# Projection prologue unrolled per batch with staging in the probability ring, and head 0's score pass moved into setup

A Trainium2 kernel in raw Bass, reviewed for correctness before it was run.

## The reference

~~~python
import numpy as np
import jax
import jax.numpy as jnp
def _softmax(x, axis=-1):
    return jax.nn.softmax(x, axis=axis)
def _gelu(x):
    return jax.nn.gelu(x, approximate=True)
def _silu(x):
    return jax.nn.silu(x)
def _sigmoid(x):
    return jax.nn.sigmoid(x)
def _layernorm(x, axis=-1, eps=1e-05):
    m = jnp.mean(x, axis=axis, keepdims=True)
    v = jnp.var(x, axis=axis, keepdims=True)
    return (x - m) / jnp.sqrt(v + eps)
def _scatter_add(tgt, idx, src, axis=0):
    return tgt.at[idx].add(src)
def _segment_sum(src, seg, n):
    return jax.ops.segment_sum(src, seg, n)
kernel_name = 'mk_seq_postln_d1_jaxref_r8_cc7ee3'
def setup_inputs(seed: int=0):
    np.random.seed(seed)
    _w = jnp.asarray
    def _L0_attn_setup():
        import jax, jax.numpy as jnp
        import numpy as np
        EMBED_DIM = 128
        NUM_HEADS = 16
        HEAD_DIM = EMBED_DIM // NUM_HEADS
        WL_CHANNELS = 16
        BATCH = 1
        SEQ = 128
        KERR = 2.7e-18 * 1000000.0
        SCALE = 1.0 / np.sqrt(HEAD_DIM)
        W_INIT = 0.02
        key = jax.random.key(seed)
        ks = jax.random.split(key, 7)
        x = jax.random.normal(ks[0], (BATCH, SEQ, EMBED_DIM), dtype=jnp.float32)
        Wq = jax.random.normal(ks[1], (EMBED_DIM, EMBED_DIM), dtype=jnp.float32) * W_INIT
        Wk = jax.random.normal(ks[2], (EMBED_DIM, EMBED_DIM), dtype=jnp.float32) * W_INIT
        Wv = jax.random.normal(ks[3], (EMBED_DIM, EMBED_DIM), dtype=jnp.float32) * W_INIT
        Wo = jax.random.normal(ks[4], (EMBED_DIM, EMBED_DIM), dtype=jnp.float32) * W_INIT
        bq = jnp.zeros((EMBED_DIM,), jnp.float32)
        bk = jnp.zeros((EMBED_DIM,), jnp.float32)
        bv = jnp.zeros((EMBED_DIM,), jnp.float32)
        bo = jnp.zeros((EMBED_DIM,), jnp.float32)
        phase_modulators = jax.random.normal(ks[5], (WL_CHANNELS, NUM_HEADS), dtype=jnp.float32)
        interference_weights = jnp.ones((WL_CHANNELS,), jnp.float32)
        return {'x': x, 'Wq': Wq, 'bq': bq, 'Wk': Wk, 'bk': bk, 'Wv': Wv, 'bv': bv, 'Wo': Wo, 'bo': bo, 'phase_modulators': phase_modulators, 'interference_weights': interference_weights}
    _L0_attn_in = _L0_attn_setup()
    def _L0_ffn_setup():
        import jax, jax.numpy as jnp
        import numpy as np
        TOP_K = 2
        key = jax.random.key(seed)
        ks = jax.random.split(key, 5)
        B, T, D, F, E = (2, 256, 128, 512, 8)
        x = jax.random.normal(ks[0], (B, T, D), dtype=jnp.float32)
        router_w = jax.random.normal(ks[1], (D, E + 1), dtype=jnp.float32) * 0.02
        router_b = jax.random.normal(ks[2], (E + 1,), dtype=jnp.float32) * 0.02
        w1 = jax.random.normal(ks[3], (E, D, F), dtype=jnp.float32) * 0.02
        w2 = jax.random.normal(ks[4], (E, F, D), dtype=jnp.float32) * 0.02
        return {'x': x, 'router_w': router_w, 'router_b': router_b, 'w1': w1, 'w2': w2}
    _L0_ffn_in = _L0_ffn_setup()
    _d = {'L0_attn_x': _L0_attn_in['x'], 'L0_attn_Wq': _L0_attn_in['Wq'], 'L0_attn_bq': _L0_attn_in['bq'], 'L0_attn_Wk': _L0_attn_in['Wk'], 'L0_attn_bk': _L0_attn_in['bk'], 'L0_attn_Wv': _L0_attn_in['Wv'], 'L0_attn_bv': _L0_attn_in['bv'], 'L0_attn_Wo': _L0_attn_in['Wo'], 'L0_attn_bo': _L0_attn_in['bo'], 'L0_attn_phase_modulators': _L0_attn_in['phase_modulators'], 'L0_attn_interference_weights': _L0_attn_in['interference_weights'], 'L0_ffn_router_w': _L0_ffn_in['router_w'], 'L0_ffn_router_b': _L0_ffn_in['router_b'], 'L0_ffn_w1': _L0_ffn_in['w1'], 'L0_ffn_w2': _L0_ffn_in['w2']}
    _x0 = _d['L0_attn_x']
    _d['L0_attn_x'] = jax.random.normal(jax.random.fold_in(jax.random.key(seed), 1), (4, 1024, 128), dtype=_x0.dtype)
    del _x0
    return _d
def reference(L0_attn_x, L0_attn_Wq, L0_attn_bq, L0_attn_Wk, L0_attn_bk, L0_attn_Wv, L0_attn_bv, L0_attn_Wo, L0_attn_bo, L0_attn_phase_modulators, L0_attn_interference_weights, L0_ffn_router_w, L0_ffn_router_b, L0_ffn_w1, L0_ffn_w2):
    def _L0_attn_ref(x, Wq, bq, Wk, bk, Wv, bv, Wo, bo, phase_modulators, interference_weights):
        import jax, jax.numpy as jnp
        import numpy as np
        EMBED_DIM = 128
        NUM_HEADS = 16
        HEAD_DIM = EMBED_DIM // NUM_HEADS
        WL_CHANNELS = 16
        BATCH = 1
        SEQ = 128
        KERR = 2.7e-18 * 1000000.0
        SCALE = 1.0 / np.sqrt(HEAD_DIM)
        W_INIT = 0.02
        B, S, E = x.shape
        H, D = (NUM_HEADS, HEAD_DIM)
        def proj(W, b):
            y = jnp.einsum('bse,ef->bsf', x, W) + b
            return y.reshape(B, S, H, D).transpose(0, 2, 1, 3)
        Q = proj(Wq, bq)
        K = proj(Wk, bk)
        V = proj(Wv, bv)
        cos_pm = jnp.cos(phase_modulators)
        def wl_step(acc, wl):
            cpm, iw = wl
            m = cpm[None, :, None, None]
            Qw = Q * m
            Kw = K * m
            scores = jnp.einsum('bhqd,bhkd->bhqk', Qw, Kw) * SCALE
            scores = scores * jnp.cos(KERR * scores * scores)
            attn = jax.nn.softmax(scores, axis=-1)
            out = jnp.einsum('bhqk,bhkd->bhqd', attn, V)
            return (acc + out * iw, None)
        acc0 = jnp.zeros((B, H, S, D), x.dtype)
        acc, _ = jax.lax.scan(wl_step, acc0, (cos_pm, interference_weights))
        combined = acc / WL_CHANNELS
        combined = combined.transpose(0, 2, 1, 3).reshape(B, S, E)
        return jnp.einsum('bse,ef->bsf', combined, Wo) + bo
    def _L0_ffn_ref(x, router_w, router_b, w1, w2):
        import jax, jax.numpy as jnp
        import numpy as np
        TOP_K = 2
        E = w1.shape[0]
        logits = x @ router_w + router_b
        probs = jax.nn.softmax(logits, axis=-1)
        top_v, top_i = jax.lax.top_k(probs, TOP_K)
        gates = jnp.sum(jax.nn.one_hot(top_i, E + 1, dtype=x.dtype) * top_v[..., None], axis=-2)
        h = jax.nn.gelu(jnp.einsum('btd,edf->ebtf', x, w1), approximate=False)
        y = jnp.einsum('ebtf,efd->ebtd', h, w2)
        out = jnp.einsum('bte,ebtd->btd', gates[..., :E], y) + gates[..., E:] * x
        return out
    x = L0_attn_x
    x = _layernorm(x + _L0_attn_ref(x, L0_attn_Wq, L0_attn_bq, L0_attn_Wk, L0_attn_bk, L0_attn_Wv, L0_attn_bv, L0_attn_Wo, L0_attn_bo, L0_attn_phase_modulators, L0_attn_interference_weights), axis=-1)
    x = _layernorm(x + _L0_ffn_ref(x, L0_ffn_router_w, L0_ffn_router_b, L0_ffn_w1, L0_ffn_w2), axis=-1)
    return x
_drawn_inputs = setup_inputs
def setup_inputs(seed=0):
    import zlib
    import numpy as np
    out = dict(_drawn_inputs(seed))
    spreads = {'L0_attn_bq': (0.0, 0.8),
     'L0_attn_bk': (0.0, 0.8),
     'L0_attn_bv': (0.0, 0.375),
     'L0_attn_bo': (0.0, 0.1),
     'L0_attn_interference_weights': (1.0, 0.6)}
    factors = {'L0_attn_Wq': 8.0,
     'L0_attn_Wk': 8.0,
     'L0_attn_Wv': 8.0,
     'L0_attn_Wo': 2.925,
     'L0_attn_phase_modulators': 8.0,
     'L0_ffn_router_w': 6.429,
     'L0_ffn_router_b': 8.0,
     'L0_ffn_w1': 5.623,
     'L0_ffn_w2': 5.541}
    for name, (base, spread) in spreads.items():
        noise = np.random.default_rng([zlib.crc32(name.encode()), seed]).standard_normal(out[name].shape)
        drawn = base * np.exp(spread * noise) if base else spread * noise
        out[name] = jnp.asarray(drawn.astype(out[name].dtype))
    for name, factor in factors.items():
        out[name] = (out[name] * factor).astype(out[name].dtype)
    return out
~~~

## The kernel before

This version passed the check below.

Parts that the change does not touch are left out, as marked.

~~~python
from contextlib import ExitStack
import numpy as np
import concourse.bass as bass
from concourse import mybir
FP32 = mybir.dt.float32
I32 = mybir.dt.int32
ALU = mybir.AluOpType
ACT = mybir.ActivationFunctionType
AX = mybir.AxisListType
TENSOR_ONLY = (mybir.EngineType.PE,)
VECTOR_ONLY = (mybir.EngineType.DVE,)
P = 128
B, S, E = 4, 1024, 128
H, D, W = 16, 8, 16
NE, F, NR = 8, 512, 9
KT = S // P
HALF = 512
NH = B * H
VC = 32
G = 4
QG = S // G
NCH = 2 * W
CK = KT // 2
SLOTS = 4
GT = 4
NG = B * S // (GT * P)
FC = F // P
TAIL = KT // GT
WC = NE * F // 4
PAIRS = NH // 2
FIRST_PAIR = H // 2
SCALE = 1.0 / np.sqrt(D)
KERR = 2.7e-18 * 1000000.0
EPS = 1e-5
SAFE_SCORE = 9000.0
SAFE_PRODUCT = SAFE_SCORE / (SCALE * D)
MAGIC = 1.5 * 2.0 ** 23
TWO_PI = (6.28125, 0.0019352436065673828, 6.357301884918343e-08)
PI = 3.1415925
RSQRT_SEED = float(0x5F3759DF)
# ... lines 41 to 43 left out
EXPONENT, MANTISSA, ONE = 0x7F800000, 0x007FFFFF, 0x3F800000
LOWEST = -(2.0 ** 30)
VSTEPS = 7
START = 1
ROWS = 9
GROUPS = 4
ROW_USE = KT
USES = 2 * KT + 1
QK_LOADS = 16 * 2 * GROUPS
def build(nc, x, wq, bq, wk, bk, wv, bv, wo, bo, pm, iw, rw, rb, w1, w2, out):
    q_dram = nc.dram_tensor("q_scratch", (NH, ROWS, S), FP32, kind="Internal").ap()
    k_dram = nc.dram_tensor("k_scratch", (NH, ROWS, S), FP32, kind="Internal").ap()
    v_dram = nc.dram_tensor("v_scratch", (B, P, KT, E), FP32, kind="Internal").ap()
    att_dram = nc.dram_tensor("att_scratch", (B * S // P, P, E), FP32, kind="Internal").ap()
# ... lines 58 to 60 left out
    with ctx:
        def sb(name, shape, dt=FP32):
            return ctx.enter_context(nc.sbuf_tensor(name, shape, dt))
        def ps(name, shape):
            return ctx.enter_context(nc.psum_tensor(name, shape, FP32))
        def sem(name):
            return ctx.enter_context(nc.semaphore(name))
# ... lines 68 to 115 left out
        flag_ready = sem("flag_ready")
        block = ctx.enter_context(nc.Block())
        def apart(engine):
            engine.nop(nofuse=True)
        scale_step = sem("scale_step")
        sine_ready = sem("sine_ready")
        x_loaded = sem("x_loaded")
        xT_ready, xT_made = sem("xT_ready"), sem("xT_made")
        q_mm, k_mm, v_mm = sem("q_mm"), sem("k_mm"), sem("v_mm")
        q_made, k_made, v_made = sem("q_made"), sem("k_made"), sem("v_made")
        peak_made = sem("peak_made")
        qkv_stored = sem("qkv_stored")
        peak_rows, peak_step = sem("peak_rows"), sem("peak_step")
        xa = scores[:, 0, 0, :].rearrange("p (t e) -> p t e", e=E)
        xT = scores[:, 0, 1, :]
        wq_sb, wk_sb, wv_sb, bv_sb = (scores[:, 0, 2, i * E:(i + 1) * E] for i in range(4))
        trig = scales_log2
        CONST_DMAS = 12
        def sync_setup(sp):
            def everywhere(ap, n):
                return ap.rearrange("(o n) -> o n", o=1).to_broadcast([P, n])
            loads = [(wq_sb[:, :], wq), (wk_sb[:, :], wk), (wv_sb[:, :], wv), (wo_sb[:, :], wo),
                     (bq_sb[:, :], bq.rearrange("(p o) -> p o", o=1)),
                     (bk_sb[:, :], bk.rearrange("(p o) -> p o", o=1)),
                     (bv_sb[:, :], everywhere(bv, E)), (bo_sb[:, :], everywhere(bo, E)),
                     (rw_sb[:, :], rw), (rb_sb[:, :], everywhere(rb, NR)),
                     (pm_sb[:, :], everywhere(pm.rearrange("w h -> (w h)"), W * H)),
                     (wl_weight[:, :], everywhere(iw, W))]
            for dst, src in loads:
                sp.dma_start(dst, src).then_inc(consts_loaded, 16)
            sp.wait_ge(edges_made, 2)
            sp.dma_start(q_dram[:, D, :], numer[0:NH, :, :].rearrange("p a s -> p (a s)")).then_inc(edges_stored, 16)
            sp.dma_start(k_dram[:, D, :], vprobs[0:NH, 0, :]).then_inc(edges_stored, 16)
            with sp.Fori(0, B) as b:
                sp.wait_ge(xT_ready, b + START)
                sp.dma_start(xa, x_tiles[bass.ds(b * KT, KT)].rearrange("t p e -> p t e")).then_inc(x_loaded, 16)
                sp.wait_ge(q_made, b + 1 + START)
                sp.dma_start(q_dram[bass.ds(b * H, H), 0:D, :], qt[:, :]).then_inc(qkv_stored, 16)
                sp.wait_ge(k_made, b + 1 + START)
                sp.dma_start(k_dram[bass.ds(b * H, H), 0:D, :], kt_[:, :]).then_inc(qkv_stored, 16)
                sp.wait_ge(v_made, b + 1 + START)
                sp.dma_start(v_dram[bass.ds(b, 1)].rearrange("o p t e -> p (o t) e"), vv[:, :, :]).then_inc(qkv_stored, 16)
        def pool_setup(pool):
            for started in (xT_ready, q_made, k_made, v_mm, v_made, peak_made, qkv_stored, probs_ready, tr_full,
                            tr_read, att_made, att_stored, gen_scores, gen_tr, ff_x1, ff_gelu, ff_expert,
                            ff_added, ff_stored, tile_x1_made, tile_parts, tile_added, tile_out_free):
                pool.sem_inc(started, START)
            nc.gpsimd.memset(numer[0:NH, :, :], 0.0).then_inc(edges_made, 1)
            nc.gpsimd.memset(vprobs[0:NH, 0, :], 1.0).then_inc(edges_made, 1)
            nc.gpsimd.memset(ident[:, :], 1.0)
            nc.gpsimd.memset(row_select[:, :], 1.0)
            nc.gpsimd.memset(headmask[:, :], 1.0)
            for e in range(NR):
                nc.gpsimd.memset(rank[:, e:e + 1], float(NR - e))
            nc.gpsimd.memset(vh[:, :, :, :], 0.0).then_inc(mask_zeroed, 1)
            pool.wait_ge(mask_zeroed, 1)
            nc.gpsimd.memset(vh[:, :, :, D:D + 1], 1.0)
            nc.gpsimd.memset(vlast[:, :, :, :], 0.0).then_inc(mask_zeroed, 1)
            pool.wait_ge(mask_zeroed, 2)
            nc.gpsimd.memset(vlast[:, :, 0, D:D + 1], EXP2_BASE)
# ... lines 176 to 180 left out
            nc.gpsimd.affine_select(out=headmask[:, :], in_=headmask[:, :], compare_op=ALU.is_ge, fill=0.0,
                                    base=0, pattern=[[-D, H]], channel_multiplier=1).then_inc(mask_zeroed, 1)
            pool.wait_ge(mask_zeroed, 3)
            nc.gpsimd.affine_select(out=headmask[:, :], in_=headmask[:, :], compare_op=ALU.is_ge, fill=0.0,
                                    base=D - 1, pattern=[[D, H]], channel_multiplier=-1).then_inc(consts_made, 1)
        def scalar_setup(act):
            act.wait_ge(scale_step, 5)
            nc.scalar.activation(trig[:, :], trig[:, :], ACT.Sin, scale=0.5).then_inc(sine_ready, 1)
            act.wait_ge(consts_loaded, 16 * CONST_DMAS)
            act.preload_act_table(ACT.Exp)
            with act.Fori(0, B) as b:
                act.wait_ge(q_mm, b + 1)
                act.wait_ge(qkv_stored, 48 * b + START)
                act.wait_ge(peak_made, b + START)
                nc.scalar.activation(qt[:, :], sc[:, 1, :], ACT.Identity, bias=bq_sb[:, 0:1]).then_inc(q_made, 1)
                act.wait_ge(k_mm, b + 1)
                nc.scalar.activation(kt_[:, :], sc[:, 0, :], ACT.Identity, bias=bk_sb[:, 0:1]).then_inc(k_made, 1)
        def tensor_setup(pe):
            pe.wait_ge(consts_made, 1)
            pe.wait_ge(consts_loaded, 16 * CONST_DMAS)
            with pe.Fori(0, B) as b:
                pe.wait_ge(x_loaded, 16 * (b + 1))
                pe.wait_ge(k_made, b + START)
                for t in range(KT):
                    last = nc.tensor.transpose(sc[:, 0, t * P:(t + 1) * P], xa[:, t, :], ident[:, :])
                last.then_inc(xT_ready, 1)
                pe.wait_ge(xT_made, b + 1)
                pe.wait_ge(q_made, b + START)
                for half in range(2):
                    cols = slice(half * HALF, (half + 1) * HALF)
                    last = nc.tensor.matmul(sc[:, 1, cols], wq_sb[:, :], xT[:, cols], start=True, stop=True)
                last.then_inc(q_mm, 1)
                for half in range(2):
                    cols = slice(half * HALF, (half + 1) * HALF)
                    last = nc.tensor.matmul(sc[:, 0, cols], wk_sb[:, :], xT[:, cols], start=True, stop=True)
                last.then_inc(k_mm, 1)
                pe.wait_ge(v_made, b + START)
                for t in range(KT):
                    last = nc.tensor.matmul(tr[:, t // 4, (t % 4) * P:(t % 4 + 1) * P], xT[:, t * P:(t + 1) * P],
                                            wv_sb[:, :], start=True, stop=True)
                last.then_inc(v_mm, 1)
            pe.wait_ge(peak_step, 1)
            for i in range(2):
                last = nc.tensor.matmul(pv[0:1, 0, i * P:(i + 1) * P], peak[:, i:i + 1], ident[:, :],
                                        start=True, stop=True)
            last.then_inc(peak_rows, 1)
        def vector_setup(dve):
            dve.wait_ge(consts_made, 1)
            nc.vector.tensor_reduce(row_sign[:, :], row_select[:, :], axis=AX.X, op=ALU.max, negate=True)
            dve.wait_ge(consts_loaded, 16 * CONST_DMAS)
            whole = vpower[:, 0, 0:W * H]
            nc.vector.tensor_scalar(wl_wide[:, :, :, :], wl_weight[:, :].rearrange("p (a o w) -> p a o w", o=1, w=2).to_broadcast([P, W // 2, 8, 2]),
                                    1.0 / W, None, ALU.mult)
# ... lines 234 to 246 left out
            nc.vector.tensor_tensor(pm_sb[:, :], trig[:, :], trig[:, :], ALU.mult).then_inc(scale_step, 1)
            dve.wait_ge(scale_step, 8)
            nc.vector.tensor_scalar(scales[:, :], pm_sb[:, :], SCALE, None, ALU.mult).then_inc(scale_step, 1)
            nc.vector.tensor_scalar(scales_log2[:, :], pm_sb[:, :], SCALE * LOG2E * 2.0 ** 23, None, ALU.mult).then_inc(scale_step, 1)
            dve.wait_ge(scale_step, 10)
            nc.vector.tensor_scalar(wl_weight[:, :], wl_weight[:, :], 1.0 / W, None, ALU.mult)
            with dve.Fori(0, B) as b:
                dve.wait_ge(xT_ready, b + 1 + START)
                dve.wait_ge(v_mm, b + START)
                nc.vector.tensor_copy(xT, sc[:, 0, :]).then_inc(xT_made, 1)
                dve.wait_ge(v_mm, b + 1 + START)
                dve.wait_ge(qkv_stored, 48 * b + START)
                nc.vector.tensor_tensor(vv[:, :, :], tr[:, :, :].rearrange("p a (t e) -> p (a t) e", e=E),
                                        bv_sb[:, :].rearrange("p (o e) -> p o e", o=1).to_broadcast([P, KT, E]),
                                        ALU.add).then_inc(v_made, 1)
                dve.wait_ge(q_made, b + 1 + START)
                nc.vector.tensor_reduce(peak[:, bass.ds(b, 1)], qt[:, :], axis=AX.X, op=ALU.max,
                                        apply_absolute_value=True)
                dve.wait_ge(k_made, b + 1 + START)
                nc.vector.tensor_reduce(peak[:, bass.ds(b + B, 1)], kt_[:, :], axis=AX.X, op=ALU.max,
                                        apply_absolute_value=True).then_inc(peak_made, 1)
            dve.wait_ge(peak_made, B + START)
            nc.vector.tensor_reduce(recip[:, 0:2], peak[:, :].rearrange("p (i b) -> p i b", b=B), axis=AX.X, op=ALU.max).then_inc(peak_made, 1)
            dve.wait_ge(peak_made, B + 1 + START)
            nc.vector.tensor_copy(peak[:, 0:2], recip[:, 0:2]).then_inc(peak_step, 1)
            dve.wait_ge(peak_rows, 1)
            nc.vector.tensor_reduce(peak_row[:, :], pv[0:1, 0, 0:2 * P].rearrange("p (i q) -> p i q", q=P), axis=AX.X,
                                    op=ALU.max).then_inc(peak_step, 1)
            dve.wait_ge(peak_step, 2)
            nc.vector.tensor_tensor(product[:, :], peak_row[:, 0:1], peak_row[:, 1:2], ALU.mult).then_inc(peak_step, 1)
            dve.wait_ge(peak_step, 3)
            nc.vector.tensor_scalar(flag[:, :], product[:, :], SAFE_PRODUCT, None, ALU.is_lt).then_inc(flag_ready, 1)
        def stepper(dve, signal, base, counted):
            def then(ins):
                ins.then_inc(signal, 1)
                counted[0] += 1
                dve.wait_ge(signal, base + counted[0])
            return then
        def over_tiles(row, nt):
# ... lines 286 to 335 left out
        att_made, att_stored = sem("att_made"), sem("att_stored")
        def load_head(sp, m):
            for g in range(GROUPS):
                rows = slice(g * (P // GROUPS), g * (P // GROUPS) + ROWS)
                sp.dma_start(head_q[rows, :], q_dram[bass.ds(m, 1)].rearrange("o r s -> (o r) s")).then_inc(qk_loaded, 16)
                sp.dma_start(head_k[rows, :], k_dram[bass.ds(m, 1)].rearrange("o r s -> (o r) s")).then_inc(qk_loaded, 16)
        def load_batch(sp, b):
            sp.dma_start(qt[:, :], q_dram[bass.ds(b * H, H), 0:D, :]).then_inc(qk_loaded, 16)
            sp.dma_start(kt_[:, :], k_dram[bass.ds(b * H, H), 0:D, :]).then_inc(qk_loaded, 16)
        def load_v(sp, b):
            sp.dma_start(vv[:, :, :], v_dram[bass.ds(b, 1)].rearrange("o p t e -> p (o t) e")).then_inc(v_loaded, 16)
        def store_att(sp, b):
            for qh in range(2):
# ... lines 349 to 363 left out
        tile_hidden, tile_hidden_copied = sem("tile_hidden"), sem("tile_hidden_copied")
        tile_parts = sem("tile_parts")
        tile_gelu, tile_added = sem("tile_gelu"), sem("tile_added")
        tile_step, tile_done, tile_stored, tile_out_free = (
            sem("tile_step"), sem("tile_done"), sem("tile_stored"), sem("tile_out_free"))
        def sync_main(sp):
            sp.wait_ge(edges_stored, 32)
            load_head(sp, 0)
            load_v(sp, 0)
            with sp.Fori(1, H + 1) as m:
                sp.wait_ge(sc_full, USES * m)
                load_head(sp, m)
            sp.wait_ge(vh_ready, H)
            load_v(sp, 1)
            sp.wait_ge(sc_full, USES * (H + 1))
            load_head(sp, H + 1)
            w1_cols, w2_cols = w1.rearrange("d e f -> d (e f)"), w2.rearrange("p e c d -> p (e c d)")
            def load_weights(sp, cols, k):
                sp.dma_start(tile_w[:, k % 2, :], cols[:, k * WC:(k + 1) * WC]).then_inc(tile_weights[k % 2], 16)
            def tile_loads(i, ahead, values=None):
                sp.wait_ge(tile_x1_made, i + START)
                sp.dma_start(tile_x[:, :], x_tiles[bass.ds(i, 1)].rearrange("o p e -> p (o e)")).then_inc(tile_in, 16)
                sp.dma_start(tile_att[:, :], att_dram[bass.ds(i, 1)].rearrange("o p e -> p (o e)")).then_inc(tile_in, 16)
                sp.wait_ge(tile_parts, 4 * i + START)
                load_weights(sp, w1_cols, 0)
                load_weights(sp, w1_cols, 1)
                if ahead:
                    m = 2 * (i + FIRST_PAIR) + 2
                    sp.wait_ge(sc_full, USES * m)
                    load_head(sp, m)
                if values is not None:
# ... lines 395 to 399 left out
                if ahead:
                    sp.wait_ge(sc_full, USES * (m + 1))
                    load_head(sp, m + 1)
                for k in range(2):
# ... lines 404 to 415 left out
        def put_values(pool, n, values, buf):
            nc.gpsimd.tensor_copy(vh[:, buf, :, 0:D], values).then_inc(vh_copied, 1)
            pool.wait_ge(vh_copied, n + 1)
            apart(pool)
# ... lines 420 to 422 left out
        def copy_values(pool, n, buf):
            pool.wait_ge(v_loaded, 16 * (n // H + 1))
            pool.wait_ge(slot_free, NCH * (n - 1) + SLOTS)
            put_values(pool, n, vv[:, :, bass.ds((n % H) * D, D)], buf)
        def pool_main(pool):
            pool.sem_inc(slot_free, SLOTS)
            pool.wait_ge(v_loaded, 16)
            put_values(pool, 0, vv[:, :, 0:D], 0)
            put_values(pool, 1, vv[:, :, D:2 * D], 1)
# ... lines 432 to 435 left out
            def store_tile(i, last=False):
# ... lines 437 to 439 left out
                pool.wait_ge(tile_done, i + 1)
                pool.dma_start(out_tiles[bass.ds(i, 1)].rearrange("o p e -> p (o e)"), tile_out[:, :]).then_inc(tile_stored, 16)
                pool.wait_ge(tile_stored, 16 * (i + 1))
                pool.sem_inc(tile_out_free, 1)
            with pool.Fori(0, PAIRS - FIRST_PAIR - 1) as i:
                store_tile(i)
            store_tile(PAIRS - FIRST_PAIR - 1, True)
        def scalar_main(act):
            act.preload_act_table(ACT.Exp)
            scale_bits = scales[0:1, :].bitcast(I32)
            scale = [act.alloc_register(f"scale_{w2}") for w2 in range(2)]
            def quads(n, first, last):
                with act.Fori(first, last) as quad:
                    for i in range(8):
                        pair, half, w2 = i // 4, (i // 2) % 2, i % 2
                        w, chunk = 4 * quad + 2 * pair + w2, NCH * n + 8 * quad + i
                        if i in (0, 2):
                            act.wait_ge(sc_free, USES * n + ROW_USE + 1 + CK * (half + 1))
                        if half == 0:
                            act.reg_load(scale[w2], scale_bits[:, bass.ds(w * H + n % H, 1)])
# ... lines 460 to 462 left out
                        nc.scalar.activation(ring[:, i % SLOTS, 0:cols],
                                             scores[:, bass.ds(n % 2, 1), half * CK:(half + 1) * CK, :].rearrange("p o k s -> p (o k s)")[:, 0:cols],
                                             ACT.Exp, scale=scale[w2]).then_inc(probs_ready, 1)
            with act.Fori(0, H) as n:
                quads(n, 0, 4)
# ... lines 468 to 477 left out
        def slot_of(use):
            return sc[:, use % 2, :]
        def max_tile(pe, m, t, slot_read=None):
            if t == 0:
                pe.wait_ge(qk_loaded, QK_LOADS * (m + 1))
            if t >= 2:
                pe.wait_ge(sc_free, USES * m + t - 1)
            elif t == 0 and not (isinstance(m, int) and m == 0):
                pe.wait_ge(sc_free, USES * m)
            if slot_read is not None:
                pe.wait_ge(*slot_read)
# ... lines 489 to 493 left out
            last.then_inc(sc_full, 1)
        def broadcast_rowmax(pe, m):
            pe.wait_ge(sc_free, USES * m + KT)
            for t in range(KT):
                last = nc.tensor.matmul(slot_of(ROW_USE)[:, t * P:(t + 1) * P], rowmax[:, t:t + 1].to_broadcast([P, P]),
                                        ident[:, :], start=True, stop=True)
            last.then_inc(sc_full, 1)
        def shifted_tile(pe, m, k):
            use = ROW_USE + 1 + k
            pe.wait_ge(sc_free, USES * m + max(use - 1, ROW_USE + 1))
            for half in range(2):
                first = (2 * (k % 2) + half) * (P // GROUPS)
# ... lines 506 to 508 left out
            last.then_inc(sc_full, 1)
        def weigh_values(pe, n, buf, pair, half):
            if pair == 0 and half == 0:
                pe.wait_ge(vh_ready, n + 1)
# ... lines 513 to 553 left out
        def tile_slice(pe, i, m, k):
            pe.wait_ge(tile_weights[k % 2], 64 * i + 16 * (k // 2 + 1))
            if k == 0:
                pe.wait_ge(sc_free, USES * (m + 1))
            elif k >= 2:
                pe.wait_ge(tile_hidden_copied, 4 * i + k - 1)
# ... lines 560 to 562 left out
        def tile_part_two(pe, i, m, wi):
            pe.wait_ge(tile_weights[wi % 2], 64 * i + 32 + 16 * (wi // 2 + 1))
            if wi == 0:
                pe.wait_ge(tile_gelu, i + 1)
                pe.wait_ge(sc_free, USES * (m + 1))
            for e in (2 * wi, 2 * wi + 1):
                for c in range(FC):
# ... lines 570 to 572 left out
            last.then_inc(tile_parts, 1)
        def head_products(pe, n, tile_no=None, part=0, more=True):
            buf = 1 if part == 2 else 0
            for quad in range(4):
# ... lines 577 to 610 left out
                    if tile_no is not None and part == 2 and 10 <= at < 14:
                        tile_part_two(pe, tile_no, n + 1 if more else n, at - 10)
            if part == 1 and tile_no is not None:
                pe.wait_ge(tile_logits_made, tile_no + 1)
            transpose_numer(pe, n, 3)
        def tensor_main(pe):
            for t in range(KT):
                max_tile(pe, 0, t)
            broadcast_rowmax(pe, 0)
            for k in range(KT):
                shifted_tile(pe, 0, k)
            with nc.Fori(0, FIRST_PAIR, engines=TENSOR_ONLY, hint_back_edge=True) as i:
                head_products(pe, 2 * i, part=1)
                head_products(pe, 2 * i + 1, part=2)
            with nc.Fori(0, PAIRS - FIRST_PAIR - 1, engines=TENSOR_ONLY, hint_back_edge=True) as i:
                n = 2 * (i + FIRST_PAIR)
                head_products(pe, n, i, 1)
                head_products(pe, n + 1, i, 2)
            head_products(pe, NH - 2, PAIRS - FIRST_PAIR - 1, 1)
            head_products(pe, NH - 1, PAIRS - FIRST_PAIR - 1, 2, more=False)
        def reduce_max(dve, m, t):
            dve.wait_ge(sc_full, USES * m + t + 1)
            nc.vector.tensor_reduce(rowmax[:, t:t + 1], sc[:, t % 2, :], axis=AX.X, op=ALU.max).then_inc(sc_free, 1)
        def set_row(dve, m):
            dve.wait_ge(sc_full, USES * m + ROW_USE + 1)
            nc.vector.scalar_tensor_tensor(head_q[:, :], sc[:, ROW_USE % 2, :], row_sign[:, 0:1], head_q[:, :],
                                           ALU.mult, ALU.add).then_inc(sc_free, 1)
        def copy_scores(dve, m, k):
            use = ROW_USE + 1 + k
            dve.wait_ge(sc_full, USES * m + use + 1)
            nc.vector.tensor_copy(scores[:, bass.ds(m % 2, 1), k, :].rearrange("p o s -> p (o s)"), sc[:, use % 2, :]).then_inc(sc_free, 1)
        def exponents(dve, m, pair, first=False):
            base = VSTEPS * (8 * m + pair)
            score = scores[:, bass.ds(m % 2, 1), KT - 1, :].rearrange("p o s -> p (o s)")
            bits, power = vbits[:, :], vpower[:, pair % 2, :]
            then = stepper(dve, vexp_step, base, [0])
            dve.wait_ge(sc_free, USES * (m + 1))
            if not first:
                dve.wait_ge(vexp_step, base)
# ... lines 650 to 662 left out
        def copy_numer(dve, n, quad, pair):
            dve.wait_ge(slot_free, SLOTS + NCH * n + 8 * quad + 4 * (pair + 1))
            dve.wait_ge(tr_full, 4 * n + quad + START)
            nc.vector.tensor_copy(numer[:, pair, :], pv[:, pair, :]).then_inc(pv_read, 1)
        def normalise(dve, n, quad):
            dve.wait_ge(tr_full, 4 * n + quad + 1 + START)
            blocks = tr[:, :, :].rearrange("p a (m c) -> p (a m) c", c=VC)
            nc.vector.reciprocal(recip[:, :], blocks[:, :, D]).then_inc(norm_step, 1)
# ... lines 671 to 678 left out
        def sum_wavelengths(dve, n):
            dve.wait_ge(tr_read, 4 * (n + 1) + START)
            dve.wait_ge(att_stored, 32 * (n // H) + START)
            nc.vector.tensor_reduce(att[:, :, bass.ds((n % H) * D, D)], parts[:, :, :, :, :].rearrange("p a t w d -> p t d a w"),
                                    axis=AX.XY, op=ALU.add).then_inc(att_made, 1)
        def tile_part_one_vector(dve, i, step, then):
            if step == 0:
# ... lines 686 to 701 left out
        def copy_hidden(dve, i, k):
            dve.wait_ge(tile_hidden, 4 * i + k + 1)
            if k == 0:
                dve.wait_ge(tile_parts, 4 * i + START)
            nc.vector.tensor_copy(tile_h[:, k * S:(k + 1) * S], sc[:, k % 2, :]).then_inc(tile_hidden_copied, 1)
        def tile_gates(dve, i, then):
            dve.wait_ge(tile_exp, i + 1)
            route(then, t_route, t_four, 1)
            then(nc.vector.scalar_tensor_tensor(tile_z[:, :], tile_x1[:, :], t_route[6][:, 0, NE:NE + 1], tile_x1[:, :], ALU.mult, ALU.add))
        def add_experts(dve, i, half, then):
            dve.wait_ge(tile_parts, 4 * i + 2 * half + 2 + START)
            for e in range(half * NE // 2, (half + 1) * NE // 2):
                ins = nc.vector.scalar_tensor_tensor(tile_z[:, :], sc[:, 1, e * P:(e + 1) * P], t_route[6][:, 0, e:e + 1],
# ... lines 715 to 719 left out
        def tile_finish(dve, i, then):
            dve.wait_ge(tile_added, i + 1 + START)
            dve.wait_ge(tile_out_free, i + START)
            layer_norm(then, tile_z[:, :], tile_out[:, :], 1, t_norm, dve).then_inc(tile_done, 1)
        def vector_head(dve, n, i=None, part=0, then=None, more=True):
            for quad in range(4):
                for wi in range(4):
# ... lines 727 to 731 left out
                    if more:
# ... lines 733 to 737 left out
                        elif 6 <= at < 10:
                            if at == 6:
                                dve.wait_ge(probs_ready, NCH * n + START)
                            copy_scores(dve, n + 1, 2 * (at - 6))
                            copy_scores(dve, n + 1, 2 * (at - 6) + 1)
# ... lines 743 to 754 left out
                        tile_gates(dve, i, then)
                    if at == 13 and part == 2:
                        tile_finish(dve, i, then)
            normalise(dve, n, 3)
            sum_wavelengths(dve, n)
        def vector_main(dve):
            for t in range(KT):
                reduce_max(dve, 0, t)
            set_row(dve, 0)
            for k in range(KT):
                copy_scores(dve, 0, k)
            exponents(dve, 0, 0, first=True)
            polynomials(dve, 0, 0)
            with nc.Fori(0, H, engines=VECTOR_ONLY, hint_back_edge=True) as n:
                vector_head(dve, n)
            def pair(i, last):
                n = 2 * (i + FIRST_PAIR)
# ... lines 772 to 779 left out
        TILE_STEPS = 60
        TILE_SLOTS = (5, 10, 11, 13)
# ... lines 782 to 790 left out
        g_p = scores[:, 1, 0, :]
        g_q = numer[:, 0, 0:P]
        g_max, g_neg, g_z, g_coef = (rowmax[:, i:i + 1] for i in range(4))
        GEN_STEPS = 11
        def sync_general(sp):
            with sp.Fori(0, B) as b:
                sp.wait_ge(att_made, H * KT * b + START)
                load_batch(sp, b)
                load_v(sp, b)
                sp.wait_ge(att_made, H * KT * (b + 1) + START)
                store_att(sp, b)
        def tensor_general(pe):
            with pe.Fori(0, NH) as n:
# ... lines 804 to 819 left out
        def scalar_general(act):
            with act.Fori(0, NH * KT) as j:
                with act.Fori(0, W) as w:
                    act.wait_ge(gen_angle, j * W + w + 1)
                    nc.scalar.activation(g_c, g_t, ACT.Sin, scale=0.5).then_inc(gen_sine, 1)
                    act.wait_ge(gen_shifted, j * W + w + 1)
                    nc.scalar.activation(g_p, g_t, ACT.Exp, bias=g_neg, accum_out=g_z).then_inc(gen_exp, 1)
        def vector_general(dve):
            with dve.Fori(0, NH) as n:
                with dve.Fori(0, KT) as t:
                    j = n * KT + t
                    dve.wait_ge(qk_loaded, 32 * (n // H + 1))
                    dve.wait_ge(v_loaded, 16 * (n // H + 1))
                    dve.wait_ge(gen_scores, j + START)
                    nc.vector.tensor_scalar(g_q, qt[:, bass.ds(t * P, P)], headmask[:, bass.ds(n % H, 1)], None,
                                            ALU.mult).then_inc(gen_masked, 1)
                    dve.wait_ge(gen_scores, j + 1 + START)
                    nc.vector.tensor_copy(g_raw, sc[:, 0, :])
                    dve.wait_ge(gen_tr, j + START)
                    nc.vector.memset(g_acc, 0.0).then_inc(gen_read, 1)
                    with dve.Fori(0, W) as w:
                        dve.wait_ge(gen_read, j + 1)
                        i = j * W + w
                        done = i * GEN_STEPS
                        nc.vector.tensor_scalar(g_s, g_raw, scales[:, bass.ds(w * H + n % H, 1)], None, ALU.mult).then_inc(gen_step, 1)
                        dve.wait_ge(gen_step, done + 1)
                        nc.vector.scalar_tensor_tensor(g_x, g_s, KERR, g_s, ALU.mult, ALU.mult).then_inc(gen_step, 1)
                        dve.wait_ge(gen_step, done + 2)
                        nc.vector.tensor_scalar(g_n, g_x, 1.0 / (2.0 * np.pi), MAGIC, ALU.mult, ALU.add).then_inc(gen_step, 1)
                        dve.wait_ge(gen_step, done + 3)
                        nc.vector.tensor_scalar(g_n, g_n, MAGIC, None, ALU.subtract).then_inc(gen_step, 1)
                        src = g_x
                        for part_no, part in enumerate(TWO_PI):
                            dve.wait_ge(gen_step, done + 4 + part_no)
                            nc.vector.scalar_tensor_tensor(g_t, g_n, -part, src, ALU.mult, ALU.add).then_inc(gen_step, 1)
                            src = g_t
                        dve.wait_ge(gen_step, done + 7)
                        nc.vector.tensor_scalar(g_t, g_t, PI, -PI, ALU.min, ALU.max).then_inc(gen_angle, 1)
                        dve.wait_ge(gen_sine, i + 1)
                        nc.vector.tensor_tensor(g_x, g_c, g_c, ALU.mult).then_inc(gen_step, 1)
                        dve.wait_ge(gen_step, done + 8)
                        nc.vector.tensor_scalar(g_x, g_x, -2.0, 1.0, ALU.mult, ALU.add).then_inc(gen_step, 1)
                        dve.wait_ge(gen_step, done + 9)
                        nc.vector.tensor_tensor(g_t, g_s, g_x, ALU.mult).then_inc(gen_step, 1)
                        dve.wait_ge(gen_step, done + 10)
                        nc.vector.tensor_reduce(g_neg, g_t, axis=AX.X, op=ALU.max, negate=True).then_inc(gen_shifted, 1)
                        dve.wait_ge(gen_exp, i + 1)
                        nc.vector.reciprocal(g_max, g_z).then_inc(gen_step, 1)
                        dve.wait_ge(gen_step, done + 11)
                        nc.vector.tensor_tensor(g_coef, g_max, wl_weight[:, bass.ds(w, 1)], ALU.mult).then_inc(gen_weighed, 1)
                        dve.wait_ge(gen_weighed, 2 * i + 1)
                        nc.vector.scalar_tensor_tensor(g_acc, g_p, g_coef, g_acc, ALU.mult, ALU.add).then_inc(gen_weighed, 1)
                        dve.wait_ge(gen_weighed, 2 * i + 2)
                        apart(dve)
                    dve.wait_ge(gen_tr, j + 1 + START)
                    nc.vector.tensor_copy(g_pT, sc[:, 1, :]).then_inc(gen_tr_read, 1)
                    dve.wait_ge(gen_pv, j + 1)
                    dve.wait_ge(att_stored, 32 * (n // H) + START)
                    nc.vector.tensor_copy(att[:, bass.ds((t % 4) * 2 + t // 4, 1), bass.ds((n % H) * D, D)].rearrange("p o d -> p (o d)"),
                                          pv[:, 0, 0:D]).then_inc(att_made, 1)
        weights = ring[:, :, :].rearrange("p s c -> p (s c)")
        w1_sb = weights[:, 0:NE * F].rearrange("p (e f) -> p e f", f=F)
# ... lines 882 to 973 left out
        def vector_ff(dve, groups):
            def body(g, then):
                dve.wait_ge(ff_in, 32 * (g + 1))
                then(nc.vector.tensor_tensor(tiles(z), tiles(xg), over_tiles(bo_sb, GT), ALU.add))
                dve.wait_ge(ff_attT, g + 1)
                nc.vector.tensor_copy(aT, pv[:, 0, :]).then_inc(ff_attT_made, 1)
                dve.wait_ge(ff_y, g + 1)
                then(nc.vector.tensor_tensor(z, z, pv[:, 1, :], ALU.add))
                layer_norm(then, z, x1, GT, g_norm, dve).then_inc(ff_x1, 1)
                dve.wait_ge(ff_x1T, g + 1)
                nc.vector.tensor_copy(x1T, pv[:, 0, :]).then_inc(ff_x1T_made, 1)
                dve.wait_ge(ff_logits, g + 1)
                then(nc.vector.tensor_tensor(lg, pv[:, 1, 0:GT * NR].rearrange("p (t r) -> p t r", r=NR), over_tiles(rb_sb, GT), ALU.add))
# ... lines 987 to 1007 left out
                body(g, stepper(dve, ff_step, FF_STEPS * g, counted))
                assert counted[0] == FF_STEPS, counted
        FF_STEPS = 53
        @block.sync
        def _(sp):
            sync_setup(sp)
            sp.wait_ge(qkv_stored, 48 * B + START)
            sp.wait_ge(flag_ready, 1)
            safe = sp.value_load(flag[0:1, 0:1], min_val=0, max_val=1)
            with sp.If(safe == 1):
                sync_main(sp)
                sync_ff(sp, TAIL)
            with sp.Else():
# ... lines 1021 to 1064 left out
_INS = ["L0_attn_x", "L0_attn_Wq", "L0_attn_bq", "L0_attn_Wk", "L0_attn_bk", "L0_attn_Wv", "L0_attn_bv",
# ... lines 1066 to 1074 left out
def kernel(**inputs):
# ... lines 1076 to 1079 left out
    for name in _INS:
        a = lay_out(name, inputs[name])
        arrays[f"in_{name}"] = a
        args.append(nc.dram_tensor(f"in_{name}", a.shape, mybir.dt.from_np(a.dtype), kind="ExternalInput").ap())
    args.append(nc.dram_tensor("out", (B, S, E), FP32, kind="ExternalOutput").ap())
# ... lines 1085 to 1088 left out
~~~

## The change

The setup phase should stop serialising on one set of projection buffers. Each batch gets its own x, Q, K and V staging in the still-idle `ring`, its own DMA semaphores, transposes through `pv` and a two-deep `xT`. Head 0 is loaded as soon as batch 0 is stored, and its row maxima and shifted scores run inside setup, overlapped with the peak test that selects the fast or general path. The main functions then begin with the exponentials instead of repeating that work.

~~~diff
--- before.py
+++ after.py
@@ -118,20 +118,24 @@
         def apart(engine):
             engine.nop(nofuse=True)
         scale_step = sem("scale_step")
         sine_ready = sem("sine_ready")
-        x_loaded = sem("x_loaded")
+        x_loaded = [sem(f"x_loaded_{b}") for b in range(B)]
         xT_ready, xT_made = sem("xT_ready"), sem("xT_made")
         q_mm, k_mm, v_mm = sem("q_mm"), sem("k_mm"), sem("v_mm")
         q_made, k_made, v_made = sem("q_made"), sem("k_made"), sem("v_made")
         peak_made = sem("peak_made")
-        qkv_stored = sem("qkv_stored")
+        qkv_stored = [sem(f"qkv_stored_{b}") for b in range(B)]
         peak_rows, peak_step = sem("peak_rows"), sem("peak_step")
-        xa = scores[:, 0, 0, :].rearrange("p (t e) -> p t e", e=E)
-        xT = scores[:, 0, 1, :]
-        wq_sb, wk_sb, wv_sb, bv_sb = (scores[:, 0, 2, i * E:(i + 1) * E] for i in range(4))
+        early = ring[:, :, :].rearrange("p s c -> p (s c)")
+        xa, qs, ks, vs = ([early[:, (4 * i + b) * S:(4 * i + b + 1) * S] for b in range(B)] for i in range(4))
+        xT = [scores[:, 1, i, :] for i in range(2)]
+        wq_sb, wk_sb, wv_sb, bv_sb = (scores[:, 1, 2, i * E:(i + 1) * E] for i in range(4))
         trig = scales_log2
         CONST_DMAS = 12
+        def all_stored(engine):
+            for b in range(B):
+                engine.wait_ge(qkv_stored[b], 48)
         def sync_setup(sp):
             def everywhere(ap, n):
                 return ap.rearrange("(o n) -> o n", o=1).to_broadcast([P, n])
             loads = [(wq_sb[:, :], wq), (wk_sb[:, :], wk), (wv_sb[:, :], wv), (wo_sb[:, :], wo),
@@ -142,26 +146,31 @@
                      (pm_sb[:, :], everywhere(pm.rearrange("w h -> (w h)"), W * H)),
                      (wl_weight[:, :], everywhere(iw, W))]
             for dst, src in loads:
                 sp.dma_start(dst, src).then_inc(consts_loaded, 16)
-            sp.wait_ge(edges_made, 2)
+            sp.wait_ge(edges_made, 3)
             sp.dma_start(q_dram[:, D, :], numer[0:NH, :, :].rearrange("p a s -> p (a s)")).then_inc(edges_stored, 16)
             sp.dma_start(k_dram[:, D, :], vprobs[0:NH, 0, :]).then_inc(edges_stored, 16)
-            with sp.Fori(0, B) as b:
-                sp.wait_ge(xT_ready, b + START)
-                sp.dma_start(xa, x_tiles[bass.ds(b * KT, KT)].rearrange("t p e -> p t e")).then_inc(x_loaded, 16)
-                sp.wait_ge(q_made, b + 1 + START)
-                sp.dma_start(q_dram[bass.ds(b * H, H), 0:D, :], qt[:, :]).then_inc(qkv_stored, 16)
-                sp.wait_ge(k_made, b + 1 + START)
-                sp.dma_start(k_dram[bass.ds(b * H, H), 0:D, :], kt_[:, :]).then_inc(qkv_stored, 16)
-                sp.wait_ge(v_made, b + 1 + START)
-                sp.dma_start(v_dram[bass.ds(b, 1)].rearrange("o p t e -> p (o t) e"), vv[:, :, :]).then_inc(qkv_stored, 16)
+            for b in range(B):
+                if b == 2:
+                    sp.wait_ge(edges_stored, 32)
+                    sp.wait_ge(qkv_stored[0], 48)
+                    load_head(sp, 0)
+                    load_v(sp, 0)
+                sp.wait_ge(q_made, b + 1)
+                sp.dma_start(q_dram[b * H:(b + 1) * H, 0:D, :], qs[b]).then_inc(qkv_stored[b], 16)
+                sp.wait_ge(k_made, b + 1)
+                sp.dma_start(k_dram[b * H:(b + 1) * H, 0:D, :], ks[b]).then_inc(qkv_stored[b], 16)
+                sp.wait_ge(v_made, b + 1)
+                sp.dma_start(v_dram[b].rearrange("p t e -> p (t e)"), vs[b]).then_inc(qkv_stored[b], 16)
+            all_stored(sp)
         def pool_setup(pool):
-            for started in (xT_ready, q_made, k_made, v_mm, v_made, peak_made, qkv_stored, probs_ready, tr_full,
+            for started in (peak_made, probs_ready, tr_full,
                             tr_read, att_made, att_stored, gen_scores, gen_tr, ff_x1, ff_gelu, ff_expert,
                             ff_added, ff_stored, tile_x1_made, tile_parts, tile_added, tile_out_free):
                 pool.sem_inc(started, START)
             nc.gpsimd.memset(numer[0:NH, :, :], 0.0).then_inc(edges_made, 1)
+            nc.gpsimd.memset(head_q[:, :], 0.0).then_inc(edges_made, 1)
             nc.gpsimd.memset(vprobs[0:NH, 0, :], 1.0).then_inc(edges_made, 1)
             nc.gpsimd.memset(ident[:, :], 1.0)
             nc.gpsimd.memset(row_select[:, :], 1.0)
             nc.gpsimd.memset(headmask[:, :], 1.0)
@@ -183,48 +192,62 @@
             pool.wait_ge(mask_zeroed, 3)
             nc.gpsimd.affine_select(out=headmask[:, :], in_=headmask[:, :], compare_op=ALU.is_ge, fill=0.0,
                                     base=D - 1, pattern=[[D, H]], channel_multiplier=-1).then_inc(consts_made, 1)
         def scalar_setup(act):
+            for b in range(B):
+                act.dma_start(xa[b].rearrange("p (t e) -> p t e", e=E),
+                              x_tiles[b * KT:(b + 1) * KT].rearrange("t p e -> p t e")).then_inc(x_loaded[b], 16)
             act.wait_ge(scale_step, 5)
             nc.scalar.activation(trig[:, :], trig[:, :], ACT.Sin, scale=0.5).then_inc(sine_ready, 1)
             act.wait_ge(consts_loaded, 16 * CONST_DMAS)
             act.preload_act_table(ACT.Exp)
-            with act.Fori(0, B) as b:
+            for b in range(B):
                 act.wait_ge(q_mm, b + 1)
-                act.wait_ge(qkv_stored, 48 * b + START)
-                act.wait_ge(peak_made, b + START)
-                nc.scalar.activation(qt[:, :], sc[:, 1, :], ACT.Identity, bias=bq_sb[:, 0:1]).then_inc(q_made, 1)
+                nc.scalar.activation(qs[b], sc[:, 1, :], ACT.Identity, bias=bq_sb[:, 0:1]).then_inc(q_made, 1)
                 act.wait_ge(k_mm, b + 1)
-                nc.scalar.activation(kt_[:, :], sc[:, 0, :], ACT.Identity, bias=bk_sb[:, 0:1]).then_inc(k_made, 1)
+                nc.scalar.activation(ks[b], sc[:, 0, :], ACT.Identity, bias=bk_sb[:, 0:1]).then_inc(k_made, 1)
         def tensor_setup(pe):
             pe.wait_ge(consts_made, 1)
+            def turn_x(b):
+                pe.wait_ge(x_loaded[b], 16)
+                if b:
+                    pe.wait_ge(xT_made, b)
+                for t in range(KT):
+                    last = nc.tensor.transpose(pv[:, t // 4, (t % 4) * P:(t % 4 + 1) * P], xa[b][:, t * E:(t + 1) * E], ident[:, :])
+                last.then_inc(xT_ready, 1)
+            turn_x(0)
             pe.wait_ge(consts_loaded, 16 * CONST_DMAS)
-            with pe.Fori(0, B) as b:
-                pe.wait_ge(x_loaded, 16 * (b + 1))
-                pe.wait_ge(k_made, b + START)
+            for b in range(B):
+                if b + 1 < B:
+                    turn_x(b + 1)
+                pe.wait_ge(xT_made, b + 1)
+                for weights, bank, made, done in ((wq_sb, 1, q_made, q_mm), (wk_sb, 0, k_made, k_mm)):
+                    if b:
+                        pe.wait_ge(made, b)
+                    for half in range(2):
+                        cols = slice(half * HALF, (half + 1) * HALF)
+                        last = nc.tensor.matmul(sc[:, bank, cols], weights, xT[b % 2][:, cols], start=True, stop=True)
+                    last.then_inc(done, 1)
+                if b:
+                    pe.wait_ge(v_made, b)
                 for t in range(KT):
-                    last = nc.tensor.transpose(sc[:, 0, t * P:(t + 1) * P], xa[:, t, :], ident[:, :])
-                last.then_inc(xT_ready, 1)
-                pe.wait_ge(xT_made, b + 1)
-                pe.wait_ge(q_made, b + START)
-                for half in range(2):
-                    cols = slice(half * HALF, (half + 1) * HALF)
-                    last = nc.tensor.matmul(sc[:, 1, cols], wq_sb[:, :], xT[:, cols], start=True, stop=True)
-                last.then_inc(q_mm, 1)
-                for half in range(2):
-                    cols = slice(half * HALF, (half + 1) * HALF)
-                    last = nc.tensor.matmul(sc[:, 0, cols], wk_sb[:, :], xT[:, cols], start=True, stop=True)
-                last.then_inc(k_mm, 1)
-                pe.wait_ge(v_made, b + START)
-                for t in range(KT):
-                    last = nc.tensor.matmul(tr[:, t // 4, (t % 4) * P:(t % 4 + 1) * P], xT[:, t * P:(t + 1) * P],
-                                            wv_sb[:, :], start=True, stop=True)
+                    last = nc.tensor.matmul(tr[:, t // 4, (t % 4) * P:(t % 4 + 1) * P], xT[b % 2][:, t * P:(t + 1) * P],
+                                            wv_sb, start=True, stop=True)
                 last.then_inc(v_mm, 1)
+            pe.wait_ge(k_made, B)
+            max_tile(pe, 0, 0)
+            pe.wait_ge(q_made, B)
+            max_tile(pe, 0, 1)
             pe.wait_ge(peak_step, 1)
             for i in range(2):
                 last = nc.tensor.matmul(pv[0:1, 0, i * P:(i + 1) * P], peak[:, i:i + 1], ident[:, :],
                                         start=True, stop=True)
             last.then_inc(peak_rows, 1)
+            for t in range(2, KT):
+                max_tile(pe, 0, t)
+            broadcast_rowmax(pe, 0)
+            for k in range(KT):
+                shifted_tile(pe, 0, k)
         def vector_setup(dve):
             dve.wait_ge(consts_made, 1)
             nc.vector.tensor_reduce(row_sign[:, :], row_select[:, :], axis=AX.X, op=ALU.max, negate=True)
             dve.wait_ge(consts_loaded, 16 * CONST_DMAS)
@@ -249,34 +272,44 @@
             nc.vector.tensor_scalar(scales[:, :], pm_sb[:, :], SCALE, None, ALU.mult).then_inc(scale_step, 1)
             nc.vector.tensor_scalar(scales_log2[:, :], pm_sb[:, :], SCALE * LOG2E * 2.0 ** 23, None, ALU.mult).then_inc(scale_step, 1)
             dve.wait_ge(scale_step, 10)
             nc.vector.tensor_scalar(wl_weight[:, :], wl_weight[:, :], 1.0 / W, None, ALU.mult)
-            with dve.Fori(0, B) as b:
-                dve.wait_ge(xT_ready, b + 1 + START)
-                dve.wait_ge(v_mm, b + START)
-                nc.vector.tensor_copy(xT, sc[:, 0, :]).then_inc(xT_made, 1)
-                dve.wait_ge(v_mm, b + 1 + START)
-                dve.wait_ge(qkv_stored, 48 * b + START)
-                nc.vector.tensor_tensor(vv[:, :, :], tr[:, :, :].rearrange("p a (t e) -> p (a t) e", e=E),
-                                        bv_sb[:, :].rearrange("p (o e) -> p o e", o=1).to_broadcast([P, KT, E]),
+            def copy_x(b):
+                dve.wait_ge(xT_ready, b + 1)
+                if b >= 2:
+                    dve.wait_ge(v_mm, b - 1)
+                nc.vector.tensor_copy(xT[b % 2], pv[:, :, :].rearrange("p a c -> p (a c)")).then_inc(xT_made, 1)
+            copy_x(0)
+            for b in range(B):
+                if b + 1 < B:
+                    copy_x(b + 1)
+                dve.wait_ge(v_mm, b + 1)
+                nc.vector.tensor_tensor(vs[b].rearrange("p (t e) -> p t e", e=E), tr[:, :, :].rearrange("p a (t e) -> p (a t) e", e=E),
+                                        bv_sb.rearrange("p (o e) -> p o e", o=1).to_broadcast([P, KT, E]),
                                         ALU.add).then_inc(v_made, 1)
-                dve.wait_ge(q_made, b + 1 + START)
-                nc.vector.tensor_reduce(peak[:, bass.ds(b, 1)], qt[:, :], axis=AX.X, op=ALU.max,
-                                        apply_absolute_value=True)
-                dve.wait_ge(k_made, b + 1 + START)
-                nc.vector.tensor_reduce(peak[:, bass.ds(b + B, 1)], kt_[:, :], axis=AX.X, op=ALU.max,
+                dve.wait_ge(q_made, b + 1)
+                nc.vector.tensor_reduce(peak[:, b:b + 1], qs[b], axis=AX.X, op=ALU.max, apply_absolute_value=True)
+                dve.wait_ge(k_made, b + 1)
+                nc.vector.tensor_reduce(peak[:, b + B:b + B + 1], ks[b], axis=AX.X, op=ALU.max,
                                         apply_absolute_value=True).then_inc(peak_made, 1)
             dve.wait_ge(peak_made, B + START)
             nc.vector.tensor_reduce(recip[:, 0:2], peak[:, :].rearrange("p (i b) -> p i b", b=B), axis=AX.X, op=ALU.max).then_inc(peak_made, 1)
             dve.wait_ge(peak_made, B + 1 + START)
             nc.vector.tensor_copy(peak[:, 0:2], recip[:, 0:2]).then_inc(peak_step, 1)
+            for t in range(2):
+                reduce_max(dve, 0, t)
             dve.wait_ge(peak_rows, 1)
             nc.vector.tensor_reduce(peak_row[:, :], pv[0:1, 0, 0:2 * P].rearrange("p (i q) -> p i q", q=P), axis=AX.X,
                                     op=ALU.max).then_inc(peak_step, 1)
             dve.wait_ge(peak_step, 2)
             nc.vector.tensor_tensor(product[:, :], peak_row[:, 0:1], peak_row[:, 1:2], ALU.mult).then_inc(peak_step, 1)
             dve.wait_ge(peak_step, 3)
             nc.vector.tensor_scalar(flag[:, :], product[:, :], SAFE_PRODUCT, None, ALU.is_lt).then_inc(flag_ready, 1)
+            for t in range(2, KT):
+                reduce_max(dve, 0, t)
+            set_row(dve, 0)
+            for k in range(KT):
+                copy_scores(dve, 0, k)
         def stepper(dve, signal, base, counted):
             def then(ins):
                 ins.then_inc(signal, 1)
                 counted[0] += 1
@@ -366,11 +399,8 @@
         tile_gelu, tile_added = sem("tile_gelu"), sem("tile_added")
         tile_step, tile_done, tile_stored, tile_out_free = (
             sem("tile_step"), sem("tile_done"), sem("tile_stored"), sem("tile_out_free"))
         def sync_main(sp):
-            sp.wait_ge(edges_stored, 32)
-            load_head(sp, 0)
-            load_v(sp, 0)
             with sp.Fori(1, H + 1) as m:
                 sp.wait_ge(sc_full, USES * m)
                 load_head(sp, m)
             sp.wait_ge(vh_ready, H)
@@ -445,8 +475,9 @@
                 store_tile(i)
             store_tile(PAIRS - FIRST_PAIR - 1, True)
         def scalar_main(act):
             act.preload_act_table(ACT.Exp)
+            all_stored(act)
             scale_bits = scales[0:1, :].bitcast(I32)
             scale = [act.alloc_register(f"scale_{w2}") for w2 in range(2)]
             def quads(n, first, last):
                 with act.Fori(first, last) as quad:
@@ -613,13 +644,8 @@
             if part == 1 and tile_no is not None:
                 pe.wait_ge(tile_logits_made, tile_no + 1)
             transpose_numer(pe, n, 3)
         def tensor_main(pe):
-            for t in range(KT):
-                max_tile(pe, 0, t)
-            broadcast_rowmax(pe, 0)
-            for k in range(KT):
-                shifted_tile(pe, 0, k)
             with nc.Fori(0, FIRST_PAIR, engines=TENSOR_ONLY, hint_back_edge=True) as i:
                 head_products(pe, 2 * i, part=1)
                 head_products(pe, 2 * i + 1, part=2)
             with nc.Fori(0, PAIRS - FIRST_PAIR - 1, engines=TENSOR_ONLY, hint_back_edge=True) as i:
@@ -757,13 +783,9 @@
                         tile_finish(dve, i, then)
             normalise(dve, n, 3)
             sum_wavelengths(dve, n)
         def vector_main(dve):
-            for t in range(KT):
-                reduce_max(dve, 0, t)
-            set_row(dve, 0)
-            for k in range(KT):
-                copy_scores(dve, 0, k)
+            all_stored(dve)
             exponents(dve, 0, 0, first=True)
             polynomials(dve, 0, 0)
             with nc.Fori(0, H, engines=VECTOR_ONLY, hint_back_edge=True) as n:
                 vector_head(dve, n)
@@ -793,8 +815,9 @@
         g_max, g_neg, g_z, g_coef = (rowmax[:, i:i + 1] for i in range(4))
         GEN_STEPS = 11
         def sync_general(sp):
             with sp.Fori(0, B) as b:
+                sp.wait_ge(sc_free, USES)
                 sp.wait_ge(att_made, H * KT * b + START)
                 load_batch(sp, b)
                 load_v(sp, b)
                 sp.wait_ge(att_made, H * KT * (b + 1) + START)
@@ -827,10 +850,10 @@
         def vector_general(dve):
             with dve.Fori(0, NH) as n:
                 with dve.Fori(0, KT) as t:
                     j = n * KT + t
-                    dve.wait_ge(qk_loaded, 32 * (n // H + 1))
-                    dve.wait_ge(v_loaded, 16 * (n // H + 1))
+                    dve.wait_ge(qk_loaded, QK_LOADS + 32 * (n // H + 1))
+                    dve.wait_ge(v_loaded, 16 * (n // H + 2))
                     dve.wait_ge(gen_scores, j + START)
                     nc.vector.tensor_scalar(g_q, qt[:, bass.ds(t * P, P)], headmask[:, bass.ds(n % H, 1)], None,
                                             ALU.mult).then_inc(gen_masked, 1)
                     dve.wait_ge(gen_scores, j + 1 + START)
@@ -1010,9 +1033,8 @@
         FF_STEPS = 53
         @block.sync
         def _(sp):
             sync_setup(sp)
-            sp.wait_ge(qkv_stored, 48 * B + START)
             sp.wait_ge(flag_ready, 1)
             safe = sp.value_load(flag[0:1, 0:1], min_val=0, max_val=1)
             with sp.If(safe == 1):
                 sync_main(sp)
~~~

## The check

The check is the build for the chip, then a run in the instruction-level simulator with its race detector on. The run must end, and the outputs must be finite and agree with the reference within bounds. The ways it can end:

A. it passes
B. a data race: two accesses to the same memory (SBUF, PSUM or DRAM) that nothing orders, a PSUM bank conflict among them
C. a semaphore race: a wait that different increments can meet, or an increment or clear that is not ordered with a wait and can change what the wait sees
D. deadlock or hang: instructions wait on each other for ever, whether the build finds the cycle, the simulator stops, or the run times out
E. NaN or inf turns up in an output or on the way
F. wrong values: finite, but they differ from the reference by more than the check allows
G. a read of memory that was never written or still holds another tile's data, or an access out of bounds
H. the build refuses the kernel: no space, an operand or instruction that the hardware rules do not allow, or a check of the builder such as low-precision accumulation
I. the chip stops the program with an error

## The review, before the run

**Ring staging.** A slot must hold `CK * S` = 4096 columns, so four slots give 16384. `(4 * i + b) * S` ends at exactly 16384, one slot each for x, Q, K and V.
- One later writer is ACT's Exp. `all_stored(act)` orders it after the twelve store DMAs.
- Exp also waits for `sc_free` of at least 13. DVE reaches that count only after its peak reductions over `qs` and `ks`.
- PE's reads of `xa` precede `q_mm` 4, hence `q_made` 4, hence the stores. Closed for Exp.

**`scores`.** `xT` and the weights moved to `scores[:, 1, ...]`, because setup now fills `scores[:, 0, k]`. On the fast path the next writer of half 1 is `copy_scores` for head 1, on DVE. DVE has by then waited for `v_mm` 4, which follows every projection matmul on PE. Closed for the fast path.

**`xT` double buffer.** `copy_x(b)` waits `v_mm >= b - 1`, so batch b-2 is fully consumed. The matmuls of b wait `xT_made >= b + 1`. Closed.

**PSUM.**
- `turn_x(b)` rewrites `pv` after `xT_made >= b`.
- `sc[:, 1]` and `sc[:, 0]` are rewritten after `q_made >= b` and `k_made >= b`. `tr` is rewritten after `v_made >= b`.
- Head 0's first two tiles wait `k_made` 4 and `q_made` 4.
- The peak matmul into `pv` follows `xT_made` 4.
- Concurrent engines stay in different banks: `sc` takes four, `pv` two, `tr` two.

**Counts.**
- `qkv_stored[b]` gets 3 x 16 and every wait is for 48. `x_loaded[b]` gets 16 from a single DMA.
- `edges_made` gets three increments and SP waits for 3.
- `load_head` issues eight DMAs, 128 = `QK_LOADS`.
- The START offset leaves both the `started` list and the waits for `xT_ready`, `q_made`, `k_made`, `v_mm` and `v_made`. `peak_made` keeps both.
- For head 0, `sc_full` runs 8 + 1 + 8 = 17 = `USES`, and `sc_free` matches it.

**Deadlock.**
- SP at b == 2 waits only for the edge stores and batch 0's stores. These depend on Pool, ACT and DVE work that does not need SP's later DMAs.
- PE at `turn_x(b + 1)` needs `copy_x(b)`, which DVE issues one trip ahead.
- At the seam, DVE increments `peak_step` before `reduce_max` 0 and 1. PE issues those two tiles, then the peak matmul, then tile 2, which needs `sc_free` 1. No cycle.

**DRAM.** The early `load_head(sp, 0)` reads row D after `edges_stored` 32 and rows 0 to 7 after `qkv_stored[0]` 48. Batch 1's stores, possibly in flight, touch heads 16 to 31 only. Later heads load after `all_stored(sp)`.

**Uninitialised reads.** `set_row` reads all 128 partitions of `head_q`, while the DMAs fill only nine rows in each group of 32. The new Pool memset covers the rest. It is ordered before the loads by `edges_made` 3, and before DVE through `qk_loaded` and `sc_full`. `shifted_tile` selects a group's first partition, which fits matmuls that read only the loaded rows, so `head_k` should need no fill.

**Numerics.** Values and formulas are unchanged. The peak product is roughly 10 x 10, far below `SAFE_PRODUCT`, about 3182, so the fast path runs.

**Least trusted place.** This is the general path and the hidden lines. In that branch `sync_general` reloads `vv` with no wait on `v_loaded` for setup's `load_v(sp, 0)`. These inputs do not take it. A left-out line that still treated `qkv_stored` as one semaphore, or a hidden alias of `head_q` or `ring`, would also break things. The added waits `sc_free, USES` and `QK_LOADS + 32 * ...` suggest that `head_q` sharing storage with `qt` was taken into account. Six more semaphores should fit.

Chances: A 84%, B 5%, C 2%, D 3%, E 1%, F 1%, G 2%, H 2%, I 0%.

Forecast: A.

## The result

The version passed the check. It also gave the right result on a Trainium2 chip.

## Why

The new overlap puts more work in flight at once, and each overlap traced below for the fast path has its own ordering edge.

**DMA completion.** The old loop had one x load in flight at a time. Now ACT issues four back to back, each with its own semaphore: `.then_inc(x_loaded[b], 16)`, and PE waits `x_loaded[b], 16`. The stores are split the same way. SP has issued batch 1's three stores before it reaches `sp.wait_ge(qkv_stored[0], 48)` in trip b == 2. With one shared counter, 48 could be made up partly of batch 1's increments while a batch 0 store was still landing. The Trainium skill's page "DMA: Bandwidth & Descriptors" describes this: an intermediate total does not say which data has landed. `load_head(sp, 0)` could then have read stale rows of `q_dram`. As written, 48 is the full count of three DMAs.

**The hand-over of `sc` to head 0.** `max_tile` skips its `sc_free` wait for t == 0 when m is the integer 0, and for t == 1 the printed lines have none. Their banks were last read by ACT's `Identity` activations: `sc[:, 0]` for K and `sc[:, 1]` for Q. The added `pe.wait_ge(k_made, B)` and `pe.wait_ge(q_made, B)` are what order those reads before the tiles. Without them, PE could write a bank that ACT was still reading.

**The seam between the peak test and the maxima.** In PE's order come tiles 0 and 1, the wait for `peak_step` 1, the peak matmul, then tile 2. In DVE's order come the increment of `peak_step` to 1, `reduce_max` 0 and 1, the wait for `peak_rows`, the flag, then `reduce_max` 2. PE's tile 2 needs `sc_free` 1 and tile 3 needs 2. Both come from the first two reductions, so no cycle forms. Had PE issued three tiles before the peak matmul, there would still be no cycle. Had DVE placed `reduce_max` 2 before its wait for `peak_rows` and its `peak_row` reduction, PE's first two tiles and peak matmul would still precede tile 2. The risky slip is moving the `peak_step` increment behind a reduction of tile 2, which PE issues only after waiting for it.

**`pv`.** The peak matmul follows `xT_made` 4, so the last transposed x has been copied out. DVE's `peak_row` read precedes `reduce_max` 2 to 7, and `broadcast_rowmax` waits for `sc_free` 8. PE therefore cannot reach a main-loop write of `pv` before that read is done.

**Staging storage.** Sixteen blocks of 1024 columns fill 16384, four slots of 4096. ACT's `all_stored(act)` orders the stores before Exp writes `ring`. Its wait for `sc_free` 13 (8 + 1 + 4) follows DVE's peak reductions. `xT` and the weights sit in `scores[:, 1]`, clear of head 0's `scores[:, 0]`. Apart from setup's own `xT` copies, DVE's writes to half 1 come after `v_mm` 4.

**Counts.** `sc_full` and `sc_free` each move by 8 + 1 + 8 = 17 = `USES`. Six names, the old `qkv_stored` among them, lose their `START` in Pool's list and in every printed wait together; a wait left at `b + 1 + START` would have hung, at the last trip at the latest.

**Initial contents.** `set_row` reads all of `head_q`, while loads fill nine rows of each 32. Pool's memset, counted into `edges_made` 3, supplies the rest.

**Not settled.** By estimate the inputs take the safe branch, so the general path is not run. There, setup's `load_v(sp, 0)` and `sync_general`'s first `load_v` both write `vv`, and no printed SP wait between them is on `v_loaded`. The allocations of `ring`, `head_q` and `qt` are in lines left out. None of the slips above was run.

## On a chip

The chip gave the right result, which covers the branch taken by these inputs. A simulator pass alone leaves open the real timing on a chip; the skill's page on DMA says that the way DMA completions interleave can mislead a shared counter, and the code answers that with one semaphore per x load and per batch of stores. The general branch remains unproven on either, by the code and an estimate of the peak product.

## The review in hindsight

The forecast of A was right. The deciding steps were the count "`qkv_stored[b]` gets 3 x 16 and every wait is for 48", the seam trace ("PE issues those two tiles, then the peak matmul, then tile 2, which needs `sc_free` 1"), and the closure of the reuse of `ring` by Exp through both `all_stored(act)` and `sc_free` 13.

There is a real gap. The review shows that "The peak matmul into `pv` follows `xT_made` 4" but not the other direction: what keeps the main loop from overwriting `pv` before DVE has read the peak row. DVE's program order together with the `sc_free` 8 wait in `broadcast_rowmax` answers it. The review also counted the split semaphores without saying why one shared counter would no longer be enough.

Its remark about `vv` on the general path holds as a reading of the printed lines only in that SP has no wait on `v_loaded` there. By the estimate, neither run took that branch.

## What to carry to other kernels

When transfers that used to run one at a time are put in flight together, give each one, or each set waited for as a whole, its own semaphore, and wait for the full count; a running total no longer says which data has landed. When work moves across a phase boundary, look for helpers that skip a wait on first use and find what now stands in for it. When a start offset is dropped, check the initial increment and every wait in the same pass. List the branches the test inputs do not take, because a passing run says nothing about how they behave.
